# A change to a kernel

A Trainium2 kernel in raw Bass. Each change is traced through the code before it is run; then its result is given, and at the end why.

## The inputs

The reference program's inputs, by name, type and shape:

~~~text
x: float32 [32, 112, 512]
ctx_512: float32 [32, 375, 128]
L0_xattn_Wq: float32 [512, 512]
L0_xattn_Wkv_expand: float32 [1024, 128]
L0_xattn_Wout: float32 [512, 512]
L0_ffn_gate_w: float32 [8, 512]
L0_ffn_expert_fc1: float32 [8, 352, 512]
L0_ffn_expert_fc2: float32 [8, 352, 512]
L0_ffn_expert_proj: float32 [8, 512, 352]
L0_ffn_shared_fc1: float32 [1408, 512]
L0_ffn_shared_fc2: float32 [1408, 512]
L0_ffn_shared_proj: float32 [512, 1408]
L0_ffn_shared_gate_w: float32 [1, 512]
~~~

## The kernel

This version passes the check below. Parts that the changes do not touch are left out, as marked.

~~~python
from contextlib import ExitStack
import numpy as np
import concourse.bass as bass
from concourse import mybir
F32 = mybir.dt.float32
F32R = mybir.dt.float32r
BF16 = mybir.dt.bfloat16
I32 = mybir.dt.int32
ALU = mybir.AluOpType
ACT = mybir.ActivationFunctionType
AX = mybir.AxisListType
P = 128
SEQ = 112
C = 512
KC = C // P
HEADS = 16
HD = C // HEADS
LAT = 128
EXPERTS = 8
TB = 4
GT = TB * SEQ
HT = GT // 2
# ... lines 23 to 25 left out
F_AT = (0, P, FE - P)
FC = len(F_AT)
ROUND = 9
# ... lines 29 to 49 stand in the diff
class Turns:
    def __init__(self, batches):
        self.batches = batches
# ... lines 53 to 63 stand in the diff
    def bank(self, stage, part=0):
        return next(bank for key, _, bank in TURNS if key[1:] == (stage, part))
def build_program(nc, x, xT, ctxT, wq, wkv, wout, gates, w_experts, w_shared, out):
    NB = x.shape[0]
    NG = NB // TB
    NTOK = NB * SEQ
    TILES = (2 * NTOK + EXPERTS * (P - 1)) // P
    ROUNDS = TILES // ROUND
    PAIRS, SINGLES = 4 * ROUNDS, ROUNDS
# ... lines 73 to 78 left out
    WJ = 2 * KC * FE + FC * C
    WS = (2 * KC + 4) * P
    ctx = ExitStack()
    with ctx:
        def sem(name):
            return ctx.enter_context(nc.semaphore(name))
        def keep(name, shape, dt=F32):
            return ctx.enter_context(nc.sbuf_tensor(name, shape, dt))
# ... lines 87 to 92 left out
        psum = ctx.enter_context(nc.psum_tensor("psum", [P, 8, 512], F32))
        def bank(b, rows=P, cols=512):
            return psum[0:rows, b, 0:cols]
        ident = keep("ident", [P, P])
# ... lines 97 to 102 left out
        def sa(name, shape, dt=F32):
            return phase_a.enter_context(nc.sbuf_tensor(name, shape, dt))
        wq_hi, wq_lo = sa("wq_hi", [P, KC, C], F32R), sa("wq_lo", [P, KC, C], F32R)
        wkv_hi, wkv_lo = sa("wkv_hi", [P, 2 * C], F32R), sa("wkv_lo", [P, 2 * C], F32R)
        xT_hi1, xT_lo1 = sa("xT_hi1", [P, KC, GT], F32R), sa("xT_lo1", [P, KC, GT], F32R)
        ctx_in = sa("ctx_in", [LAT, GT])
# ... lines 109 to 117 stand in the diff
        zero_ids = sa("zero_ids", [P, SLOTS // P], I32)
        gates_sb = sa("gates_sb", [P, KC, EXPERTS + 1])
        before_f = sa("before_f", [SEQ, SEQ])
        ones_f = sa("ones_f", [SEQ, P])
        neg_half = sa("neg_half", [SEQ, 1])
        list_at = sa("list_at", [P, TB, EXPERTS])
# ... lines 124 to 130 stand in the diff
        xn2 = sa("xn2", [SEQ, 2, C])
        xn2T = sa("xn2T", [P, 2, KC, SEQ])
# ... lines 133 to 146 left out
        jb = {n: sa("jb_" + n, [P, EXPERTS]) for n in
              ("total", "begin", "begin2", "end2", "at", "late", "odd_at", "from_pair", "from_odd", "pair", "odd", "tile")}
        spilled = sa("spilled", [P, 1])
        tile_cols = sa("tile_cols", [P, 2])
        v_sb = sa("v_sb", [SEQ, 2, C])
# ... lines 152 to 156 left out
        rinvT = sa("rinvT", [P, KC * SEQ])
        attnT = sa("attnT", [P, KC * SEQ])
# ... lines 159 to 165 stand in the diff
        phase_a.close()
        phase_c = ExitStack()
        def sc(name, shape, dt=F32):
            return phase_c.enter_context(nc.sbuf_tensor(name, shape, dt))
        y_c = [sc(f"y_c{i}", [P, C]) for i in range(3)]
        wj_hi1, wj_lo1 = sc("wj_hi1", [P, WJ], F32R), sc("wj_lo1", [P, WJ], F32R)
        xg = [sc(f"xg{i}", [P, C]) for i in range(3)]
# ... lines 173 to 176 left out
        base0 = sc("base0", [P, SB, C])
# ... lines 178 to 185 left out
        def s0(name, shape, dt=F32):
            return phase_b0.enter_context(nc.sbuf_tensor(name, shape, dt))
# ... lines 188 to 197 left out
        def sb(name, shape, dt=F32):
            return phase_b.enter_context(nc.sbuf_tensor(name, shape, dt))
        base = sb("base", [P, SB, C])
# ... lines 201 to 204 left out
        routed = sb("routed", [P, 2, 2, C])
# ... lines 206 to 212 left out
        ws_hi, ws_lo = [[ws_first[part][:, :]] + [ws_rest[part][:, i, :] for i in range(SC - 1)] for part in range(2)]
        phase_b.close()
# ... lines 215 to 228 stand in the diff
        xn2_stored = [sem(f"xn2_stored{i}") for i in range(2)]
        xn2T_stored = [sem(f"xn2T_stored{i}") for i in range(2)]
        filled = {b: sem(f"filled{b}") for b in range(4, 8)}
        emptied = {b: sem(f"emptied{b}") for b in range(4, 8)}
        w_fc_loaded = [sem(f"w_fc_loaded{i}") for i in range(3)]
        w_pj_loaded = [sem(f"w_pj_loaded{i}") for i in range(3)]
        ids_loaded = [sem(f"ids_loaded{i}") for i in range(3)]
        gathered = [sem(f"gathered{i}") for i in range(3)]
        y_stored = [sem(f"y_stored{i}") for i in range(3)]
        CN = ("wc_hi_made wc_split xT_done gT_hi_made gT_split h1_done silu_made h2_done h_made "
              "hT_done hT_hi_made hT_split y_done y_emptied phase_c_done").split()
        S.update({n: sem(n) for n in CN})
# ... lines 241 to 243 left out
        S.update({n: sem(n) for n in BN})
# ... lines 245 to 348 left out
        HALVES = ((0, 1), (2, 3))
        turns = Turns(NB)
        nth, there = turns.nth, turns.there
# ... lines 352 to 361 left out
        def wait_filled(eng, g, j, stage, part=0):
            eng.wait_ge(filled[turns.bank(stage, part)], nth(g, j, stage, part))
        def wait_emptied(eng, g, j, stage, part=0):
            eng.wait_ge(emptied[turns.bank(stage, part)], nth(g, j, stage, part))
# ... lines 366 to 376 left out
        def settled(eng):
            eng.sem_inc(S["waits_over"], 1)
        def is_first(g):
            return isinstance(g, int) and g == 0
# ... lines 381 to 389 left out
        def queries_ready(eng, g, j, m):
            if not is_first(g):
                wait_emptied(eng, g - 1, m, "q")
            elif j == 0:
                wait_emptied(eng, 0, -1, "q0", m // 2)
            else:
                wait_emptied(eng, 0, m // 2, "q0", 2 + m // 2)
        def before(g, n):
            return not isinstance(g, int) or g < n
        x_tok = x.rearrange("b s c -> s b c")
# ... lines 400 to 406 left out
        def _(sp):
            def load_xT(t):
                if t >= TB:
# ... lines 410 to 431 stand in the diff
                sp.dma_start(w0_raw[i], w_shared[i]).then_inc(w0_loaded[i], 16)
            def load_chunk0(c):
# ... lines 434 to 443 left out
            def body(g):
                for j in range(TB):
# ... lines 446 to 465 left out
                    if there(g, j, 3):
                        sp.wait_ge(S["xn2_ready"], t - 2)
                        sp.dma_start(normed_rows[bass.ds(t - 3, 1)].rearrange("a s c -> (a s) c"),
                                     xn2[:, (j + 1) % 2, :]).then_inc(xn2_stored[(j + 1) % 2], 16)
                        wait_emptied(sp, g, j, "normT")
                        sp.dma_start(normedT_cols[bass.ds(t - 3, 1)].rearrange("a p k s -> (a p) k s"),
# ... lines 472 to 481 stand in the diff
                                 route_of(g - 1)[:, :, :]).then_inc(S["route_stored"], 16)
            groups(body)
            for c in TAIL_CHUNKS:
                load_chunk0(c)
            def expert_of(q, m):
                settled(sp)
                at = 2 * PAIRS + q if m == 4 else 8 * q + 2 * m
                return sp.value_load(tiles_i[0:1, 0, bass.ds(at, 1)], min_val=0, max_val=EXPERTS - 1)
# ... lines 490 to 513 left out
            def load_ids(q, k):
# ... lines 515 to 520 left out
                at = 8 * q + k if k < 8 else 2 * PAIRS + q if k == 8 else 8 * (q + 1) + k - ROUND
                row = sp.value_load(tiles_i[0:1, 1, bass.ds(at, 1)], min_val=0, max_val=SLOTS // P - 1)
                sp.dma_start(tile_ids[:, k % ROUND:k % ROUND + 1], lists_of[bass.ds(row, 1)].rearrange("a p j -> (a p) j")).then_inc(ids_loaded[b], 16)
            def store_y(q, k):
                if is_tile(q, k):
                    at = 8 * (q - 1) + k + ROUND if k < -1 else 2 * PAIRS + q - 1 if k == -1 else 8 * q + k if k < 8 else 2 * PAIRS + q
# ... lines 527 to 543 left out
            def slot(q, k):
# ... lines 545 to 632 left out
        def _(pe):
            def product(out_ap, pairs):
                n, last = 0, 3 * len(pairs) - 1
                for (ah, al), (bh, bl) in pairs:
                    for u, v in ((ah, bh), (ah, bl), (al, bh)):
                        mm = pe.matmul(out_ap, u, v, start=(n == 0), stop=(n == last))
                        n += 1
                return mm
            def take(g, j, stage, part=0):
                count = nth(g, j, stage, part) - 1
                b = turns.bank(stage, part)
                at_least(pe, emptied[b], count)
                return b
            def weight_means():
                pe.wait_ge(S["mean_step"], 1)
                pe.wait_ge(w_loaded[1], 16)
                for k in range(KC):
                    mm = pe.matmul(bank(0), mean_f[:, :], wq_raw[:, k, :], start=(k == 0), stop=(k == KC - 1))
                mm.then_inc(S["mean_step"], 1)
            def keys(b, ms, at, to):
                for i, m in enumerate(ms):
                    cols = slice(m * P, (m + 1) * P)
                    mm = product(psum[:, b, i * HT:(i + 1) * HT], [((wkv_hi[:, cols], wkv_lo[:, cols]), (ctx_hi[:, at:to], ctx_lo[:, at:to]))])
                mm.then_inc(filled[b], 1)
            def queries(b, g, ms, at, to):
                n = to - at
                for i, m in enumerate(ms):
                    cols = slice(m * P, (m + 1) * P)
# ... lines 661 to 678 stand in the diff
                if there(g, j, -TB):
                    pe.wait_ge(S["xT_split"], TB * (g + 2))
                    queries(take(g, j, "q"), g + 1, (j,), 0, GT)
                if there(g, j, -2):
                    pe.wait_ge(S["ctx_split"], halves_split(g, j))
                    keys(take(g, j, "k"), HALVES[j % 2], at, to)
# ... lines 685 to 697 left out
            def project0(c):
# ... lines 699 to 703 left out
                for j in range(SB):
                    tok = slice(j * P, (j + 1) * P)
                    a_hi, a_lo = hs0_hi[:, c % 2, tok], hs0_lo[:, c % 2, tok]
                    for q, (u, v) in enumerate(((a_hi, w_hi), (a_hi, w_lo), (a_lo, w_hi))):
                        mm = pe.matmul(bank(j), u, v, start=(c == 0 and q == 0), stop=(c == SC - 1 and q == 2))
                mm.then_inc(S["proj0_done"], 1)
            def ranks(g, j):
# ... lines 711 to 713 left out
                b = take(g, j, "rank")
                pe.matmul(bank(b, SEQ, TB * EXPERTS), before_f[:, :], rt["pick"][:, :, :].rearrange("p b e -> p (b e)"), start=True, stop=False)
                pe.matmul(bank(b, SEQ, TB * EXPERTS), ones_f[:, 0:SEQ], chosen[:, 0:TB, :].rearrange("p b e -> p (b e)"),
                          start=False, stop=True).then_inc(filled[b], 1)
            def step(g, j):
                t = g * TB + j
                tok = slice(j * SEQ, (j + 1) * SEQ)
# ... lines 721 to 726 stand in the diff
                            pe.wait_ge(S["exp_done"], 2 * (t - 1) + i + 1)
                        elif i == 0:
                            pe.wait_ge(S["consts_copied"], 2)
                        settled(pe)
                        for b in range(4):
                            for r in HALVES[i]:
                                rows = slice(r * HD, (r + 1) * HD)
                                at, to = b * HD, min((b + 1) * HD, SEQ)
                                pe.matmul(psum[at:to, r, 0:TB * SEQ], ident_r[rows, r * HD:r * HD + to - at], mask_r[rows, b, :],
                                          start=True, stop=False)
                    for m in range(KC):
                        if j == 0 or (is_first(g) and j == 2 and m % 2 == 0):
# ... lines 739 to 741 left out
                        for r in range(4):
                            rows = slice(r * HD, (r + 1) * HD)
                            mm = pe.matmul(psum[0:SEQ, r, m * SEQ:(m + 1) * SEQ], qT[g % 2][rows, m, tok], kT[rows, m, tok],
                                           start=False, stop=(m == KC - 1))
                    mm.then_inc(S["scores_done"], 1)
                if there(g, j, 1):
                    pe.wait_ge(S["exp_done"], 2 * t)
                    for i in range(4):
                        b = take(g, j, "probsT", i)
                        for r in range(4):
                            mm = pe.transpose(psum[0:SEQ, b, r * SEQ:(r + 1) * SEQ],
                                              probs[:, (j + 1) % 2, 4 * r + i, :], ident[0:SEQ, 0:SEQ])
                        mm.then_inc(filled[b], 1)
                if there(g, j, 1):
                    pe.wait_ge(S["rinv_spread"], t)
                    b = take(g, j, "sumT")
                    for m in range(KC):
                        mm = pe.transpose(psum[:, b, m * SEQ:(m + 1) * SEQ], rinv_wide[:, 4 * m:4 * m + 4, :].rearrange("s h d -> s (h d)"),
                                          ident[0:SEQ, 0:SEQ])
                    mm.then_inc(filled[b], 1)
                if there(g, j, 1):
                    wait_emptied(pe, g, j - 1, "value")
                    b = take(g, j, "outT")
                    for m in range(KC):
                        wait_emptied(pe, g, j, "probsT", m)
                        for r in range(4):
                            h = 4 * m + r
                            mm = pe.matmul(psum[r * HD:(r + 1) * HD, b, m * SEQ:(m + 1) * SEQ], v_sb[:, (j + 1) % 2, h * HD:(h + 1) * HD],
                                           probsT[:, h, :], start=True, stop=True)
                    mm.then_inc(filled[b], 1)
                def normT():
                    if there(g, j, 3):
                        pe.wait_ge(S["xn2_ready"], t - 2)
                        b = take(g, j, "normT")
                        for k in range(KC):
                            mm = pe.transpose(psum[:, b, k * SEQ:(k + 1) * SEQ], xn2[:, (j + 1) % 2, k * P:(k + 1) * P], ident[0:SEQ, 0:SEQ])
# ... lines 778 to 794 left out
                if there(g, j, 3):
# ... lines 796 to 799 left out
                    for k in range(KC):
                        mm = pe.matmul(bank(b, SEQ, EXPERTS + 1), xn2T[:, (j + 1) % 2, k, :], gates_sb[:, k, :],
# ... lines 802 to 815 left out
            for c in TAIL_CHUNKS:
                hidden0(c)
                if c == TAIL_CHUNKS[0]:
                    pe.wait_ge(S["table_step"], TABLE_STEPS - 1)
                    for i in range(2):
                        mm = pe.matmul(psum[0:1, 6, i * TILES:(i + 1) * TILES], tile_cols[0:TILES, i:i + 1], ident[0:TILES, 0:TILES], start=True, stop=True)
                    mm.then_inc(S["table_step"], 1)
                project0(c - 1)
            def tokens(q, k):
# ... lines 825 to 828 left out
                for c in range(KC):
                    mm = pe.transpose(psum[:, XT_BANK, c * P:(c + 1) * P], xg[b][:, c * P:(c + 1) * P], ident[:, :])
# ... lines 831 to 844 left out
            def rows_up(q, k):
# ... lines 846 to 848 left out
                for i, at in enumerate(F_AT):
                    mm = pe.transpose(psum[:, HT_BANK, i * P:(i + 1) * P], h_c[:, at:at + P], ident[:, :])
# ... lines 851 to 866 left out
            def slot(q, k):
# ... lines 868 to 903 left out
            def project_s(g, i):
# ... lines 905 to 911 left out
                for j in range(SB):
                    tok = slice(j * P, (j + 1) * P)
                    a_hi, a_lo = hs_hi[:, i % 2, tok], hs_lo[:, i % 2, tok]
                    for q, (u, v) in enumerate(((a_hi, w_hi), (a_hi, w_lo), (a_lo, w_hi))):
                        mm = pe.matmul(bank(j), u, v, start=(i == 0 and q == 0), stop=(i == SC - 1 and q == 2))
# ... lines 917 to 927 left out
        def _(act):
            def weights_hi(n):
                raw, hi, _ = SPLITS[n][1:]
                if SPLITS[n][0] == 1:
                    act.wait_ge(S["wq_centred"], n)
                else:
                    act.wait_ge(w_loaded[SPLITS[n][0]], 16)
                act.activation(hi, raw, ACT.Copy).then_inc(S["w_hi_made"], 1)
# ... lines 936 to 939 left out
            def evacuate(g, j, stage, part, dst, ms, at, to):
                b = turns.bank(stage, part)
                wait_filled(act, g, j, stage, part)
                act.activation(dst[:, ms[0]:ms[-1] + 1, at:to], bank(b, P, GT).rearrange("p (m s) -> p m s", m=len(ms)),
                               ACT.Copy).then_inc(emptied[b], 1)
            def first_front():
                for t in range(2):
                    x_hi(t)
                weights_hi(0)
                weights_hi(1)
                weights_hi(2)
                for i in range(2):
# ... lines 952 to 963 stand in the diff
            def pj0_high(c):
                act.activation(pj0_hi[:, c % 3, :], w0_raw[c % 2][:, 2 * KC * P:WS], ACT.Copy).then_inc(S["pj0_hi_made"], 1)
# ... lines 966 to 977 left out
            def body(g):
                if is_first(g):
                    first_front()
                for j in range(TB):
                    t = g * TB + j
                    def rinv_to_rows():
# ... lines 984 to 987 left out
                        act.activation(rinvT[:, :], bank(b, P, GT), ACT.Copy).then_inc(emptied[b], 1)
                    if there(g, j, 0):
                        b = turns.bank("value")
                        wait_filled(act, g, j, "value")
                        act.activation(v_sb[:, j % 2, :], bank(b, SEQ), ACT.Copy).then_inc(emptied[b], 1)
                    if there(g, j, 1):
                        for i in range(4):
                            b = turns.bank("probsT", i)
                            wait_filled(act, g, j, "probsT", i)
                            act.activation(probsT[:, 4 * i:4 * i + 4, :].rearrange("s h q -> s (h q)"), bank(b, SEQ, GT), ACT.Copy).then_inc(emptied[b], 1)
                        if not there(g, j, 0):
                            rinv_to_rows()
                    if there(g, j, 0):
                        at_least(act, S["rinv_made"], t - 1)
                        for i in range(2):
                            act.wait_ge(S["max_made"], 2 * t + i + 1)
# ... lines 1004 to 1010 stand in the diff
                                rinv_to_rows()
                    if there(g, j, 1):
# ... lines 1013 to 1020 left out
                            fc0_high(0)
                    if j == TB - 1 and there(g, 0, 4):
# ... lines 1023 to 1032 stand in the diff
                        x_hi(t + 2 * TB)
                    if isinstance(g, int) and g >= NG:
                        if g == NG and j == 0:
# ... lines 1036 to 1073 left out
            def slot(q, k):
# ... lines 1075 to 1120 left out
        def _(pool):
# ... lines 1122 to 1130 left out
            def late_consts():
# ... lines 1132 to 1137 left out
                pool.iota(token_last[:, :], pattern=[[SEQ, TB]], base=(NG - 1) * GT, channel_multiplier=1).then_inc(S["consts_made"], 1)
# ... lines 1139 to 1141 left out
            pool.memset(mean_f[:, :], 1.0 / C).then_inc(S["mean_step"], 1)
            pool.memset(neg_half[:, :], -0.5).then_inc(S["consts_made"], 1)
            pool.memset(ident[:, :], 0.0).then_inc(S["pow_step"], 1)
            pool.wait_ge(S["pow_step"], 1)
# ... lines 1146 to 1158 stand in the diff
                    wait_filled(pool, g - 1, 2 * half + 1, "value")
                pool.wait_ge(S["ctx_loaded"], 16 * (g + 1))
                settled(pool)
                pool.tensor_scalar(ctx_hi[:, at:to], ctx_in[:, at:to], 1.0, 0.0, ALU.mult, ALU.add).then_inc(S["ctx_hi_made"], 1)
                pool.wait_ge(S["ctx_hi_made"], n)
                pool.tensor_tensor(ctx_lo[:, at:to], ctx_in[:, at:to], ctx_hi[:, at:to].bitcast(F32), ALU.subtract).then_inc(S["ctx_split"], 1)
            def scatter(n, items):
                pool.wait_ge(S["slots_ready"], n)
                settled(pool)
# ... lines 1168 to 1171 left out
            def move_ids(n):
                pool.wait_ge(S["lists_stored"], 16 * 2 * TB * n)
# ... lines 1174 to 1184 stand in the diff
                    t = g * TB + j
                    if there(g, j, 1):
# ... lines 1187 to 1189 left out
                        settled(pool)
                        pool.tensor_copy(rinv_wide[:, :, :], rinv[:, :].unsqueeze(2).to_broadcast([SEQ, HEADS, HD])).then_inc(S["rinv_spread"], 1)
                    if there(g, j, 3):
                        inverse_root(mv2, rs2, (j + 1) % 2, "stats2", "rstd2_made", t - 2)
# ... lines 1194 to 1196 left out
                        pool.wait_ge(S["rstd2_made"], 2 * (t - 2))
                        settled(pool)
                        pool.tensor_scalar(xn2[:, (j + 1) % 2, :], x1[:, (j + 1) % 2, :], mv2[:, (j + 1) % 2, 0:1], rs2[:, (j + 1) % 2, 1:2],
                                           ALU.subtract, ALU.mult).then_inc(S["xn2_ready"], 1)
                    if j == 0 and before(g, NG):
# ... lines 1202 to 1209 stand in the diff
                                pool.wait_ge(S["lists_zeroed"], 16)
                            else:
# ... lines 1212 to 1259 left out
            def shared_body(g):
                for b in range(SB):
                    at_least(pool, S["routed_added"], 2 * (SB * g + b - 1))
                    pool.wait_ge(S["slot_b_made"], g + 1)
                    settled(pool)
# ... lines 1265 to 1269 left out
        def _(dve):
            CONSTS = 2 + 4 * EXPERTS + 1 + 2 * STEPS + 1
            def stats(src, stat, mv, slot, raw_sem, done_sem, n):
                at_least(dve, S[done_sem], n - 1)
                dve.bn_stats(stat[:, :], src).then_inc(S[raw_sem], 1)
                dve.wait_ge(S[raw_sem], n)
                settled(dve)
# ... lines 1277 to 1284 stand in the diff
                dve.tensor_tensor(wq_raw[:, :, cols], wq_raw[:, :, cols], bank(0)[:, cols].unsqueeze(1).to_broadcast([P, KC, C // 2]),
                                  ALU.subtract).then_inc(S["wq_centred"], 1)
            def weights_lo(n):
                _, raw, hi, lo = SPLITS[n]
                dve.wait_ge(S["w_hi_made"], n + 1)
                dve.tensor_tensor(lo, raw, hi.bitcast(F32), ALU.subtract).then_inc(S["w_split"], 1)
            def x_lo(t):
                cols = slice(t % TB * SEQ, (t % TB + 1) * SEQ)
                dve.wait_ge(S["xT_hi_made"], t + 1)
                dve.tensor_tensor(xT_lo[t // TB % 2][:, :, cols], xT_raw[:, t % TB, :, :],
                                  xT_hi[t // TB % 2][:, :, cols].bitcast(F32), ALU.subtract).then_inc(S["xT_split"], 1)
            def mask_copies():
                dve.wait_ge(S["consts_made"], 6)
                dve.tensor_copy(ident_r[:, :], ident[:, :]).then_inc(S["consts_copied"], 1)
                dve.tensor_copy(mask_r[:, :, :].rearrange("p b (t s) -> p b t s", t=TB),
                                mask_f[:, :, 0:SEQ].unsqueeze(2).to_broadcast([P, 4, TB, SEQ])).then_inc(S["consts_copied"], 1)
            def late_consts():
                for e in range(EXPERTS):
                    dve.memset(prefer[:, :, e:e + 1], float(EXPERTS - e)).then_inc(S["consts_copied"], 1)
                    dve.memset(list_at[:, :, e:e + 1], float(e * LIST)).then_inc(S["consts_copied"], 1)
                    dve.memset(expert_no[:, e:e + 1], float(e)).then_inc(S["consts_copied"], 1)
                    dve.memset(expert_at[:, e:e + 1], float(e * LIST // P)).then_inc(S["consts_copied"], 1)
                dve.memset(chosen[:, :, :], 0.0).then_inc(S["consts_copied"], 1)
                for c in range(STEPS):
                    for half in range(2):
# ... lines 1310 to 1327 stand in the diff
            def rows_copy(g, j):
                t = g * TB + j
                if there(g, j, 3):
# ... lines 1331 to 1333 left out
                    b = turns.bank("normT")
                    wait_filled(dve, g, j, "normT")
                    dve.tensor_copy(xn2T[:, (j + 1) % 2, :, :].rearrange("p k s -> p (k s)"), bank(b, P, GT)).then_inc(emptied[b], 1)
            def logits_out(g, j):
                if there(g, j, 3):
                    at_least(dve, S["router_z"], 2 * (g - 1) if j < 3 else 2 * g)
                    b = turns.bank("router")
                    wait_filled(dve, g, j, "router")
                    dve.tensor_copy(logits[:, (j + 1) % TB, :], bank(b, SEQ, EXPERTS + 1)).then_inc(emptied[b], 1)
                if j == 2 and routes(g):
# ... lines 1344 to 1346 left out
                    dve.tensor_tensor(rt["rank"][:, :, :], bank(b, SEQ, TB * EXPERTS).rearrange("s (b e) -> s b e", b=TB),
                                      list_at[0:SEQ, :, :], ALU.add).then_inc(emptied[b], 1)
# ... lines 1349 to 1358 left out
            def step(g, j):
                t = g * TB + j
                if there(g, j, 1):
                    dve.wait_ge(S["exp_done"], 2 * t)
# ... lines 1363 to 1376 stand in the diff
                    n0_low(j - 1)
                if is_late(g, 2) and not is_late(g) and j == 2:
# ... lines 1379 to 1386 stand in the diff
                    x_lo(t + 2 * TB - 1)
                if there(g, j, 1):
                    at_least(dve, S["attnT_split"], t - 1)
                    b = turns.bank("outT")
                    wait_emptied(dve, g, j, "sumT")
                    wait_filled(dve, g, j, "outT")
                    dve.tensor_tensor(attnT[:, :], bank(b, P, GT), rinvT[:, :], ALU.mult).then_inc(emptied[b], 1)
                if there(g, j, 2):
# ... lines 1395 to 1397 left out
                    at_least(dve, S["xn2_ready"], t - 3)
                    b = turns.bank("proj")
                    wait_filled(dve, g, j, "proj")
                    dve.tensor_tensor(x1[:, j % 2, :], bank(b, SEQ), x_res[:, j % 2, :], ALU.add).then_inc(emptied[b], 1)
# ... lines 1402 to 1405 left out
                if there(g, j, 2):
                    wait_emptied(dve, g, j, "proj")
                    stats(x1[:, j % 2, :], stat2, mv2, j % 2, "stat2_raw", "stats2", t - 1)
                if there(g, j, 1):
                    dve.wait_ge(S["attnT_hi_made"], t)
# ... lines 1411 to 1416 stand in the diff
                count = [0]
                def link(ins):
# ... lines 1419 to 1423 left out
            def spread(v):
                return v.unsqueeze(2).to_broadcast(wide)
# ... lines 1426 to 1493 left out
                link(dve.tensor_scalar(jb["at"][:, :], ends[:, :, 0], spilled[:, 0:1], 2.0 * PAIRS - 1, ALU.add, ALU.add))
# ... lines 1495 to 1499 left out
                link(dve.tensor_tensor(jb["at"][:, :], jb["at"][:, :], jb["tile"][:, :], ALU.add))
# ... lines 1501 to 1517 left out
                dve.tensor_tensor(jb["at"][:, :], jb["at"][:, :], jb["end2"][:, :], ALU.subtract).then_inc(S["place_step"], 1)
                dve.wait_ge(S["place_step"], 3)
                dve.tensor_scalar(last_by[:, :], jb["at"][:, :], float(P), None, ALU.mult).then_inc(S["place_step"], 1)
# ... lines 1521 to 1597 left out
            def slot(q, k):
# ... lines 1599 to 1702 left out
    x, ctx, wq, wkv, wout, gate, e1, e2, ep, s1, s2, sp, sg = f
# ... lines 1704 to 1710 left out
        for i, at in enumerate(F_AT):
# ... lines 1712 to 1735 left out
~~~

## The check

Each version is built for the chip and then run in the instruction-level simulator with its race detector on. The run must end, and the outputs must be finite and agree with the reference within bounds. A version can fail by a data race, a semaphore race, a deadlock, NaN or inf, wrong values, a read of memory that it has not written, or a refusal by the build. The simulator fills memory that was never written with NaN and refuses most reads of bytes that still belong to an earlier tile.

## Change 1, to the kernel above

~~~diff
--- before.py
+++ after.py
@@ -29,21 +29,25 @@
 FS = 1408
 SC = FS // P
 EPS = 1e-5
-MASKED = -1.0e36
+MASKED = -3.0e38
 SCALE = HD ** -0.5
 def at_least(eng, sem, count):
     if isinstance(count, int) and count <= 0:
         return
     eng.wait_ge(sem, count)
 TURNS = [((-1, stage, k), 0, bank) for stage, k, bank in
-         (("k0", 0, 6), ("k0", 1, 7), ("q0", 0, 5), ("q0", 1, 4))]
+         (("k0", 0, 6), ("k0", 1, 7), ("root0", 0, 6), ("q0", 0, 5), ("q0", 1, 4))]
 for _j in range(TB):
     TURNS += [((_j, "value", 0), 0, 4)]
+    if _j == 1:
+        TURNS += [((_j, "root1", 0), None, 6)]
     TURNS += [((_j, "probsT", k), 1, (7, 5, 4, 6)[k]) for k in range(4)]
     TURNS += [((_j, "sumT", 0), 1, 5), ((_j, "outT", 0), 1, 7),
               ((_j, "normT", 0), 3, 6), ((_j, "proj", 0), 2, 4), ((_j, "router", 0), 3, 6)]
     if _j == 2:
         TURNS += [((_j, "rank", 0), 2 * TB, 4)]
+    if _j == 0:
+        TURNS += [((_j, "root", 0), "next", 6)]
     if _j < 2:
         TURNS += [((_j, "q0", 2 + _j), None, 6)]
     TURNS += [((_j, "q", 0), -TB, 5), ((_j, "k", 0), -2, 7)]
@@ -53,11 +57,13 @@
     def there(self, g, j, lag):
         if j < 0 or lag is None:
             return g == 0
+        if lag == "next":
+            return g >= 1 and (g + 1) * TB < self.batches
         return 0 <= g * TB + j - lag < self.batches
     def of(self, g, b):
         return [key for key, lag, bank in TURNS if bank == b and self.there(g, key[0], lag)]
     def nth(self, g, j, stage, part=0):
-        if stage not in ("k0", "q0") and j < 0:
+        if stage not in ("k0", "q0", "root0") and j < 0:
             g, j = g - 1, j + TB
         b = self.bank(stage, part)
         return sum(len(self.of(i, b)) for i in range(g)) + self.of(g, b).index((j, stage, part)) + 1
@@ -109,9 +115,11 @@
         ctx_hi, ctx_lo = sa("ctx_hi", [LAT, GT], F32R), sa("ctx_lo", [LAT, GT], F32R)
         qT, kT = [sa(f"qT{i}", [P, KC, GT]) for i in range(2)], sa("kT", [P, KC, GT])
         mask_f = qT[0]
-        x_in = sa("x_in", [SEQ, TB, C])
+        x_in = sa("x_in", [SEQ, 2, C])
         xT_raw = sa("xT_raw", [P, TB, KC, SEQ])
         mean_f = sa("mean_f", [P, P])
+        root_wide = sa("root_wide", [SEQ, TB, P])
+        rootT = [sa(f"rootT{i}", [P, GT]) for i in range(2)]
         wkv_raw = sa("wkv_raw", [P, 2 * C])
         mask_r = sa("mask_r", [P, 4, TB * SEQ], BF16)
         ident_r = sa("ident_r", [P, P], BF16)
@@ -124,7 +132,7 @@
         token_id = sa("token_id", [SEQ, TB], I32)
         stat1, stat2 = sa("stat1", [SEQ, 6]), sa("stat2", [SEQ, 6])
         mv1, mv2 = sa("mv1", [SEQ, 2, 2]), sa("mv2", [SEQ, 2, 2])
-        rs1, rs2 = sa("rs1", [SEQ, 2, 2]), sa("rs2", [SEQ, 2, 2])
+        rs1, rs2 = sa("rs1", [SEQ, TB, 2]), sa("rs2", [SEQ, 2, 2])
         smax = sa("smax", [SEQ, 4, 4])
         minus_max = sa("minus_max", [SEQ, 4, 4])
         x1 = sa("x1", [SEQ, 2, C])
@@ -159,7 +167,7 @@
         aT_hi, aT_lo = sa("aT_hi", [P, 2, KC, SEQ], F32R), sa("aT_lo", [P, 2, KC, SEQ], F32R)
         x_res = sa("x_res", [SEQ, 2, C])
         wout_hi, wout_lo = sa("wout_hi", [P, KC, C], F32R), sa("wout_lo", [P, KC, C], F32R)
-        sa("gap_a", [P, 464])
+        sa("gap_a", [P, 72])
         n0_hi, n0_lo = sa("n0_hi", [P, KC, ST], F32R), sa("n0_lo", [P, KC, ST], F32R)
         xT_hi, xT_lo = [n0_hi[:, :, 0:GT], xT_hi1[:, :, :]], [n0_lo[:, :, 0:GT], xT_lo1[:, :, :]]
         fc0_first = [sa(n, [P, 2 * KC * P], F32R) for n in ("fc0_hi0", "fc0_lo0")]
@@ -215,14 +223,14 @@
         names = (
             "w_hi_made w_split gates_loaded consts_made consts_copied lists_zeroed "
             "ctx_loaded ctx_hi_made ctx_split "
-            "mean_step wq_centred xT_split stats1 rstd1_made stats2 rstd2_made xn2_ready "
+            "mean_step wq_centred xT_split roots_spread stats1 rstd1_made stats2 rstd2_made xn2_ready "
             "smax_made max_made scores_done exp_done xT_hi_made attnT_hi_made attnT_split rinv_made rinv_spread "
             "router_z router_exp choice_step choice_ready slot_step slots_ready lists_stored ids_moved stat1_raw stat2_raw z_step "
             "route_stored table_step place_step table_ready pow_step "
             "waits_over phase_a_done").split()
         S = {n: sem(n) for n in names}
         w_loaded = [sem(f"w_loaded{n}") for n in range(3)]
-        x_loaded = [sem(f"x_loaded{j}") for j in range(TB)]
+        x_loaded = [sem(f"x_loaded{j}") for j in range(2)]
         xT_loaded = [sem(f"xT_loaded{j}") for j in range(TB)]
         xres_loaded = [sem(f"xres_loaded{i}") for i in range(2)]
         x1_stored = [sem(f"x1_stored{i}") for i in range(2)]
@@ -410,22 +418,25 @@
                     sp.wait_ge(S["xT_split"], t - TB + 1)
                 sp.dma_start(xT_raw[:, t % TB, :, :], xT[t]).then_inc(xT_loaded[t % TB], 16)
             def load_x(t):
-                if t >= TB:
-                    sp.wait_ge(S["stats1"], t - TB + 1)
-                sp.dma_start(x_in[:, t % TB, :], x_tok[:, t, :]).then_inc(x_loaded[t % TB], 16)
+                if t >= 2:
+                    sp.wait_ge(S["stats1"], t - 1)
+                sp.dma_start(x_in[:, t % 2, :], x_tok[:, t, :]).then_inc(x_loaded[t % 2], 16)
             sp.dma_start(WEIGHTS[1][1], WEIGHTS[1][0]).then_inc(w_loaded[1], 16)
+            for t in range(2):
+                load_x(t)
+                load_xT(t)
             sp.dma_start(ctx_in[:, :], ctxT[0]).then_inc(S["ctx_loaded"], 16)
-            load_xT(0)
-            load_xT(1)
             sp.dma_start(WEIGHTS[0][1], WEIGHTS[0][0]).then_inc(w_loaded[0], 16)
-            load_x(0)
             for t in range(2, TB):
+                load_x(t)
+                load_xT(t)
+            for t in range(TB, 2 * TB):
                 load_xT(t)
             sp.dma_start(WEIGHTS[2][1], WEIGHTS[2][0]).then_inc(w_loaded[2], 16)
             sp.dma_start(gates_sb[:, :, :].rearrange("p k e -> p (k e)"), gates).then_inc(S["gates_loaded"], 16)
-            for t in range(1, TB):
+            for t in range(TB, 2 * TB + 1):
                 load_x(t)
-            for t in range(TB, 2 * TB):
+            for t in range(2 * TB, 2 * TB + 2):
                 load_xT(t)
             sp.wait_ge(S["w_split"], 4)
             for i in range(2):
@@ -472,10 +483,10 @@
                                      xn2T[:, (j + 1) % 2, :, :]).then_inc(xn2T_stored[(j + 1) % 2], 16)
                     if isinstance(g, int) and g >= NG:
                         tail_loads(g, j)
-                    if there(g, j, -2 * TB):
-                        load_xT(t + 2 * TB)
-                    if there(g, j, -TB):
-                        load_x(t + TB)
+                    if there(g, j, -2 * TB - 2):
+                        load_xT(t + 2 * TB + 2)
+                    if there(g, j, -2 * TB - 1):
+                        load_x(t + 2 * TB + 1)
                 if routes(g):
                     sp.wait_ge(S["slots_ready"], g - 1)
                     sp.dma_start(route_rows[bass.ds(g - 2, 1)].rearrange("a s b f -> (a s) b f"),
@@ -661,18 +672,27 @@
                     mm = product(psum[:, b, i * n:(i + 1) * n], [((wq_hi[:, k, cols], wq_lo[:, k, cols]), (xT_hi[g % 2][:, k, at:to], xT_lo[g % 2][:, k, at:to]))
                                                                  for k in range(KC)])
                 mm.then_inc(filled[b], 1)
+            def roots(g, j, stage):
+                pe.wait_ge(S["roots_spread"], 1 if j < 0 else g + 2)
+                b = take(g, j, stage)
+                for i in range(TB):
+                    mm = pe.transpose(psum[:, b, i * SEQ:(i + 1) * SEQ], root_wide[:, i, :], ident[0:SEQ, 0:SEQ])
+                mm.then_inc(filled[b], 1)
             def first_front():
                 weight_means()
                 pe.wait_ge(S["w_split"], 1)
                 pe.wait_ge(S["ctx_split"], 1)
                 for i in range(2):
                     keys(take(0, -1, "k0", i), HALVES[i], 0, HT)
+                roots(0, -1, "root0")
                 pe.wait_ge(S["xT_split"], 2)
                 for i in range(2):
                     pe.wait_ge(S["w_split"], 2 + i)
                     queries(take(0, -1, "q0", i), 0, HALVES[i], 0, HT)
             def next_front(g, j):
                 at, to = half_of(j)
+                if j == 0 and there(g, j, "next"):
+                    roots(g, j, "root")
                 if is_first(g) and j < 2:
                     pe.wait_ge(S["xT_split"], TB)
                     queries(take(0, j, "q0", 2 + j), 0, HALVES[j], HT, GT)
@@ -721,6 +741,8 @@
                 if there(g, j, 0):
                     b = take(g, j, "value")
                     product(bank(b, SEQ), [((ctx_hi[:, tok], ctx_lo[:, tok]), (wkv_hi[:, C:2 * C], wkv_lo[:, C:2 * C]))]).then_inc(filled[b], 1)
+                if is_first(g) and j == 1:
+                    roots(g, j, "root1")
                 if there(g, j, 0):
                     for i in range(2):
                         if not (is_first(g) and j == 0):
@@ -952,12 +974,9 @@
                     evacuate(0, -1, "k0", i, kT, HALVES[i], 0, HT)
                 x_hi(2)
                 x_hi(3)
-                weights_hi(3)
-                act.wait_ge(S["consts_copied"], 2)
-                for i in range(2):
-                    evacuate(0, -1, "q0", i, qT[0], HALVES[i], 0, HT)
                 for t in range(TB, 2 * TB):
                     x_hi(t)
+                weights_hi(3)
             def fc0_high(c):
                 act.wait_ge(w0_loaded[c % 2], 16 * (c // 2 + 1))
                 act.activation(fc0_hi[c % 2], w0_raw[c % 2][:, 0:2 * KC * P], ACT.Copy).then_inc(S["fc0_hi_made"], 1)
@@ -1004,7 +1023,7 @@
                             for r in HALVES[i]:
                                 for m in range(KC):
                                     done = act.activation(probs[:, j % 2, 4 * r + m, :], psum[0:SEQ, r, m * SEQ:(m + 1) * SEQ], ACT.Exp,
-                                                          bias=minus_max[:, r, m:m + 1], scale=rs1[:, j % 2, 1:2],
+                                                          bias=minus_max[:, r, m:m + 1], scale=SCALE,
                                                           accum_out=rsum[:, j % 2, 4 * m + r:4 * m + r + 1])
                             done.then_inc(S["exp_done"], 1)
                             if i == 0 and there(g, j, 1):
@@ -1023,10 +1042,6 @@
                         act.wait_ge(S["router_z"], 2 * g)
                         act.activation(rt["e"][:, :, :], rt["z"][:, :, :], ACT.Exp).then_inc(S["router_exp"], 1)
                         act.activation(rt1["ge"][:, :], rt1["g"][:, :], ACT.Exp, scale=-1.0).then_inc(S["router_exp"], 1)
-                    if is_first(g) and j < 2:
-                        evacuate(0, j, "q0", 2 + j, qT[0], HALVES[j], HT, GT)
-                    if there(g, j, -TB):
-                        evacuate(g, j, "q", 0, qT[(g + 1) % 2], (j,), 0, GT)
                     if there(g, j, -2):
                         evacuate(g, j, "k", 0, kT, HALVES[j % 2], *half_of(j))
                     if there(g, j, -2 * TB):
@@ -1146,13 +1161,14 @@
             pool.affine_select(out=ident[:, :], in_=ident[:, :], compare_op=ALU.not_equal, fill=1.0, base=0,
                                pattern=[[-1, P]], channel_multiplier=1).then_inc(S["consts_made"], 1)
             pool.wait_ge(S["consts_made"], 2)
-            def inverse_root(mv, rs, slot, stats_sem, made_sem, n, times=1.0):
+            def inverse_root(mv, rs, slot, stats_sem, made_sem, n, to=None):
+                to = slot if to is None else to
                 at_least(pool, S[made_sem], 2 * n - 2)
                 pool.wait_ge(S[stats_sem], n)
                 settled(pool)
-                pool.tensor_scalar(rs[:, slot, 0:1], mv[:, slot, 1:2], EPS, times, ALU.add, ALU.mult).then_inc(S[made_sem], 1)
+                pool.tensor_scalar(rs[:, to, 0:1], mv[:, slot, 1:2], EPS, 1.0, ALU.add, ALU.mult).then_inc(S[made_sem], 1)
                 pool.wait_ge(S[made_sem], 2 * n - 1)
-                pool.tensor_tensor(rs[:, slot, 1:2], rs[:, slot, 0:1], neg_half[:, :], ALU.pow).then_inc(S[made_sem], 1)
+                pool.tensor_tensor(rs[:, to, 1:2], rs[:, to, 0:1], neg_half[:, :], ALU.pow).then_inc(S[made_sem], 1)
             def split_context(n, g, half):
                 at, to = half * HT, (half + 1) * HT
                 if not is_first(g):
@@ -1174,11 +1190,23 @@
                 settled(pool)
                 pool.tensor_scalar(token_id[:, :], token_id[:, :], float(GT), 1.0, ALU.add, ALU.mult).then_inc(S["ids_moved"], 1)
                 pool.wait_ge(S["ids_moved"], n)
-            def scaled_root(t):
-                inverse_root(mv1, rs1, t % 2, "stats1", "rstd1_made", t + 1, SCALE ** -2)
+            def row_root(t):
+                inverse_root(mv1, rs1, t % 2, "stats1", "rstd1_made", t + 1, t % TB)
+            def spread_roots(g):
+                if g == 1:
+                    wait_filled(pool, 0, -1, "root0")
+                elif g == 2:
+                    wait_filled(pool, 0, 1, "root1")
+                elif g > 2:
+                    wait_filled(pool, g - 2, 0, "root")
+                pool.wait_ge(S["rstd1_made"], 2 * TB * (g + 1))
+                settled(pool)
+                pool.tensor_copy(root_wide[:, :, :], rs1[:, :, 1].unsqueeze(2).to_broadcast([SEQ, TB, P])).then_inc(S["roots_spread"], 1)
             split_context(1, 0, 0)
+            for t in range(TB):
+                row_root(t)
+            spread_roots(0)
             mask_consts()
-            scaled_root(0)
             late_consts()
             def body(g):
                 for j in range(TB):
@@ -1202,8 +1230,14 @@
                         split_context(2 * g + 2, g, 1)
                     if j == 2 and before(g, NG - 1):
                         split_context(2 * g + 3, g + 1, 0)
-                    if there(g, j, -1):
-                        scaled_root(t + 1)
+                    if is_first(g) and j == 0:
+                        for n in range(TB, 2 * TB):
+                            row_root(n)
+                        spread_roots(1)
+                    if there(g, j, -2 * TB):
+                        row_root(t + 2 * TB)
+                    if j == TB - 1 and there(g, j, -2 * TB):
+                        spread_roots(g + 2)
                     if routes(g - 1) and before(g, NG + 1):
                         if j == 0:
                             if isinstance(g, int) and g == 3:
@@ -1277,8 +1311,8 @@
                 dve.bn_aggr(mv[:, slot, :], stat[:, :]).then_inc(S[done_sem], 1)
             def stats1(t):
                 at_least(dve, S["rstd1_made"], 2 * (t - 1))
-                dve.wait_ge(x_loaded[t % TB], 16 * (t // TB + 1))
-                stats(x_in[:, t % TB, :], stat1, mv1, t % 2, "stat1_raw", "stats1", t + 1)
+                dve.wait_ge(x_loaded[t % 2], 16 * (t // 2 + 1))
+                stats(x_in[:, t % 2, :], stat1, mv1, t % 2, "stat1_raw", "stats1", t + 1)
             def centre(half):
                 cols = slice(half * C // 2, (half + 1) * C // 2)
                 dve.wait_ge(S["mean_step"], 2)
@@ -1310,18 +1344,52 @@
                         dve.memset(steps_f[:, :, half, c:c + 1], float((2 * c + half) * P)).then_inc(S["consts_copied"], 1)
                 dve.wait_ge(S["consts_made"], 12)
                 dve.tensor_copy(tile_no[:, :], tile_no_i[:, :]).then_inc(S["consts_copied"], 1)
+            def roots_out(g, j, stage):
+                b = turns.bank(stage)
+                wait_filled(dve, g, j, stage)
+                dve.tensor_copy(rootT[0 if j < 0 else (g + 1) % 2][:, :], bank(b, P, GT)).then_inc(emptied[b], 1)
+            def first_queries(j, part):
+                at, to = (0, HT) if part < 2 else (HT, GT)
+                ms = HALVES[part % 2]
+                b = turns.bank("q0", part)
+                wait_filled(dve, 0, j, "q0", part)
+                dve.wait_ge(emptied[6], 2)
+                dve.tensor_tensor(qT[0][:, ms[0]:ms[-1] + 1, at:to], bank(b, P, GT).rearrange("p (m s) -> p m s", m=2),
+                                  rootT[0][:, at:to].unsqueeze(1).to_broadcast([P, 2, HT]), ALU.mult).then_inc(emptied[b], 1)
+            def queries_out(g, j):
+                b = turns.bank("q")
+                wait_filled(dve, g, j, "q")
+                if g:
+                    wait_emptied(dve, g, 0, "root")
+                else:
+                    wait_emptied(dve, 0, 1, "root1")
+                dve.tensor_tensor(qT[(g + 1) % 2][:, j, :], bank(b, P, GT), rootT[(g + 1) % 2][:, :], ALU.mult).then_inc(emptied[b], 1)
+            def step_before(g, j):
+                if is_first(g) and j in (1, 2):
+                    first_queries(j - 1, 1 + j)
+                if is_first(g) and j == 1:
+                    roots_out(0, 1, "root1")
+                if j and there(g, j - 1, -TB):
+                    if j == 1 and there(g, 0, "next"):
+                        roots_out(g, 0, "root")
+                    queries_out(g, j - 1)
             x_lo(0)
+            stats1(0)
             x_lo(1)
+            stats1(1)
             weights_lo(0)
+            stats1(2)
+            stats1(3)
             centre(0)
             centre(1)
             weights_lo(1)
             weights_lo(2)
-            mask_copies()
-            stats1(0)
             x_lo(2)
             x_lo(3)
-            weights_lo(3)
+            mask_copies()
+            roots_out(0, -1, "root0")
+            for i in range(2):
+                first_queries(-1, i)
             for t in range(TB, 2 * TB):
                 x_lo(t)
             SLOT_STEPS = 6
@@ -1363,14 +1431,14 @@
                     if there(g, j, 2):
                         dve.wait_ge(S["rinv_spread"], t - 1)
                     dve.reciprocal(rinv[:, :], rsum[:, (j + 1) % 2, :]).then_inc(S["rinv_made"], 1)
+                step_before(g, j)
                 if there(g, j, 0):
-                    dve.wait_ge(S["rstd1_made"], 2 * (t + 1))
                     dve.wait_ge(S["scores_done"], t + 1)
                     for i in range(2):
                         scores = psum[0:SEQ, 2 * i:2 * i + 2, 0:GT].rearrange("s r (m k) -> s r m k", m=4)
                         dve.tensor_reduce(smax[:, 2 * i:2 * i + 2, :], scores, AX.X, ALU.max).then_inc(S["smax_made"], 1)
                         dve.wait_ge(S["smax_made"], 2 * t + i + 1)
-                        dve.tensor_scalar(minus_max[:, 2 * i:2 * i + 2, :], smax[:, 2 * i:2 * i + 2, :], rs1[:, j % 2, 1:2], -1.0, ALU.mult, ALU.mult).then_inc(S["max_made"], 1)
+                        dve.tensor_scalar(minus_max[:, 2 * i:2 * i + 2, :], smax[:, 2 * i:2 * i + 2, :], -SCALE, None, ALU.mult).then_inc(S["max_made"], 1)
                 if is_late(g) and (g == NG - 1 or (g == NG and j == 0)):
                     choices(*((g, j - 1) if j else (g - 1, TB - 1)))
                 if is_late(g, 2) and not is_late(g) and j:
@@ -1379,8 +1447,12 @@
                     fc0_low(0)
                 if is_late(g) and g == NG - 1 and j == 0:
                     n0_low(3)
-                if there(g, j, -1):
-                    stats1(t + 1)
+                if is_first(g) and j == 0:
+                    for n in range(TB, 2 * TB):
+                        stats1(n)
+                    weights_lo(3)
+                if there(g, j, -2 * TB):
+                    stats1(t + 2 * TB)
                 if not is_late(g, 0):
                     rows_copy(g, j)
                 if there(g, j, 1 - 2 * TB) and t:
@@ -1411,6 +1483,8 @@
                     hi = aT_hi[:, (j + 1) % 2, :, :].rearrange("p k s -> p (k s)")
                     dve.tensor_tensor(aT_lo[:, (j + 1) % 2, :, :].rearrange("p k s -> p (k s)"), attnT[:, :],
                                       hi.bitcast(F32), ALU.subtract).then_inc(S["attnT_split"], 1)
+                if j == TB - 1 and there(g, j, -TB):
+                    queries_out(g, j)
                 if is_late(g, 0) or not is_late(g, 2) or (j < TB - 1 and not is_late(g)):
                     choices(g, j)
             def chain(sem_name, n0):
~~~

### Trace

1. Hunks in order.
   - `MASKED` goes from -1.0e36 to -3.0e38.
   - TURNS gains root0, root1 and root, all on bank 6. `there` gains the lag "next", and `nth` exempts root0.
   - x_in shrinks to 2 slots. root_wide and two rootT are new. rs1 gets 4 slots, and gap_a goes from 464 to 72.
   - roots_spread is new, and x_loaded drops to two.
   - SP's preload order and distances change.
   - PE gains `roots`.
   - ACT loses the q evacuations and the rs1 scale, and weights_hi(3) moves later.
   - Pool gains row_root and spread_roots.
   - DVE gains roots_out, first_queries and queries_out. stats1 runs ahead and weights_lo(3) moves into step(0,0).

2. Does -3.0e38 overflow? It is below the bf16 and fp32 maximum of about 3.4e38. Each masked score gets one product, ident_r (1) times mask_r, and the other terms are zero. A score of ordinary size keeps the sum finite. `scale=SCALE` is 0.177, which gives about -5.3e37, and exp gives 0. Closed.

3. Values: previously exp multiplied by rstd times SCALE. Now q is multiplied by rstd per token, and SCALE is applied to both the score and the maximum. root_wide[s,i,:] is rs1[s,i,1] repeated P times. Its transpose puts it at column i*112+s on all 128 partitions, matching qT's token columns. The bank holds 448 of 512 columns. Consistent.

4. Space: x_in -4096 bytes, root_wide +2048, rootT +3584, rs1 +16, gap_a -1568. The sum is -16 bytes, so there is no growth. The later-phase overlays are partly left out. The new buffers sit beside x_in, xT_raw and mean_f, which are front-end data.

5. Bank 6 in group 0. TURNS give k0=1, root0=2, q0 part 2=3, root1=4, probsT3 at j=1 =5, q0 part 3=6.
   - PE issues keys, roots root0, next_front(0,0), then in step(0,1) value, root1, scores and probsT, then next_front(0,1). This matches.
   - DVE step_before(0,1) empties 3, then 4. ACT empties 5. step_before(0,2) empties 6 ahead of DVE's scores_done wait, which PE's queries_ready needs.
   - Each `take` waits for every earlier emptying, so no two increments of emptied[6] can swap.

6. Start-up deadlock?
   - SP load_x(2) needs stats1>=1 and load_x(3) needs 2. DVE does x_lo(0), stats1(0), x_lo(1), stats1(1) on loads issued earlier.
   - stats1(2) needs rstd1_made>=2 and stats1(3) needs 4. Pool supplies them after split_context, whose ctx load precedes load_x(2).
   - load_xT(6) and (7) need xT_split 3 and 4. x_lo(2) and (3) follow weights_lo(2), and ACT reaches x_hi(2) after evacuating k0, which needs only w_split 1 and ctx_split 1.
   - WEIGHTS[2] comes after load_xT(7), and weights_hi(3) comes after x_hi(7). No cycle.

7. load_x(4..8) waits for stats1>=3..7. Counts 5 to 8 come in DVE step(0,0), which needs the first scores and no later SP load. stats1(5), (6) and (7) need rstd1_made 8, 10 and 12 from Pool body(0), j=0. load_x(8) needs 7 before stats1(8). SP's later `w_split` 4 is met by weights_lo(3), just before stats1(8). Closed.

8. Steady trip, t: SP loads xT(t+10) on xT_split>=t+7, given by DVE at t-1, and x(t+9) on stats1>=t+8, also given at t-1. stats1(t+8) uses the load from SP trip t-1. Slot t%2 is reused only after stats1(t-2), so the counts agree. The last trips are cut by matching `there` lags.

9. Pool reuse: spread_roots(1) reads rs1 column 1, then row_root(8) follows. Its first write is column 0, unread by the copy. Column 1 is written after waiting for count 17, from an instruction after the copy. root_wide index 1 waits for root0, index 2 for root1, index g for root(g-2,0). PE root at group g needs roots_spread g+2, supplied in group g-1, j=3. Closed.

10. mask_f is qT[0], and ACT's `consts_copied` wait left. Who orders the new write? DVE runs mask_copies, then roots_out, and first_queries waits emptied[6]>=2, roots_out's own increment, later in DVE order than the copies. The Trainium skill gives VectorE as strict FIFO. That wait also covers the read of rootT[0].

11. ACT no longer waits on q before x_hi(t+8) overwrites xT_hi[g%2]. The last reader is q(g-1,3). ACT at (g,0) first waits for value(g,0), a later PE matmul, and the Trainium skill states that matmuls complete in program order. In group 0, columns HT and up are rewritten at j=2, after value(0,2), which is later than both q0 halves. DVE's x_lo follows its own q waits.

12. qT[(g+1)%2] is rewritten from step_before(g,1). Its readers are the scores of g-1, and DVE already waited scores_done for them. PE reads group g+1 only after `wait_emptied(pe, g, m, "q")`. The last quarter is emptied at the end of step(g,3). rootT is written after its previous user two groups earlier. Closed.

13. Root at (g,0), g>=1, waits for router(g,0) on bank 6 to be emptied. The DVE call site of logits_out and PE's order of router against next_front are left out. choices(g,0) runs at the end of step(g,0) for g<=NG-2, ahead of step_before(g,1). The printed lines show no reversal, though this is the weakest point.

14. Operands: the query multiplies take one PSUM and one SBUF input and write SBUF. Pool touches only SBUF. fp32 transposes go to PSUM. weights_lo(3) precedes the attnT_split increments in DVE order, hence precedes projection. SP holds its later staging loads behind w_split 4.

15. Forecast: no printed line leads to a failure. The riskiest new access is first_queries writing over mask_f in qT[0], closed by the wait on emptied[6]>=2. The remaining doubt is a deadlock on bank 6 through the left-out router order, and overlays in later phases. A pass is expected.

Verdict before the run: it passes the check (chance of passing: 77 in 100).

### Result

The version passed the check. It also gave the right result on a Trainium2 chip.

## Why change 1 passed

A near version deadlocked:

~~~text
DeadlockException: Deadlock detected!
simulate(): machine quiescent with 27 timeline(s) still parked — deadlock:
  core 0 I-10118: parked on SemWait { wait: SyncWait { sync_type: semaphore, id: 165, ant_name: Some("filled7"), wait_mode: sem_ge_imm, wait_value: Some(3), wait_reg: None }, receive_overhead_ns: 8 }
  core 0 I-105: parked on SemWait { wait: SyncWait { sync_type: semaphore, id: 166, ant_name: Some("emptied4"), wait_mode: sem_ge_imm, wait_value: Some(7), wait_reg: None }, receive_overhead_ns: 0 }
[cut]
~~~

From that version to this one:

~~~diff
--- before.py
+++ after.py
@@ -40,4 +40,6 @@
 for _j in range(TB):
     TURNS += [((_j, "value", 0), 0, 4)]
+    if _j == 1:
+        TURNS += [((_j, "root1", 0), None, 6)]
     TURNS += [((_j, "probsT", k), 1, (7, 5, 4, 6)[k]) for k in range(4)]
     TURNS += [((_j, "sumT", 0), 1, 5), ((_j, "outT", 0), 1, 7),
@@ -47,6 +49,4 @@
     if _j == 0:
         TURNS += [((_j, "root", 0), "next", 6)]
-    if _j == 1:
-        TURNS += [((_j, "root1", 0), None, 6)]
     if _j < 2:
         TURNS += [((_j, "q0", 2 + _j), None, 6)]
~~~

The riskiest place is bank 6's turn order in group 0. `nth` takes its counts from TURNS, so TURNS must list the turns of each bank as PE issues them. This rule comes from the code.

PE issues root1 in `step(0, 1)`, after value and before the scores and probsT. Here TURNS gives k0=1, root0=2, q0 part 2=3, root1=4, probsT part 3=5, q0 part 3=6. So `take` waits for emptied6 at 3, which DVE's `first_queries(0, 2)` brings, and `roots_out(0, 1, "root1")` brings 4.

The near version lists root1 after probsT, so probsT part 3 is 4 and root1 is 5. PE then waits for emptied6 to reach 4 before root1. That emptying is ACT's copy of a probsT transpose which PE issues only after root1: a cycle.

The message fits. filled7 at 3 is k0 part 1, k at j=0, then probsT part 0 at j=1, for which ACT waits. emptied4 at 7 is proj at j=2, so that instruction is a downstream waiter. The printed lines of the message do not name PE's wait on emptied6, so that link is likely, from the code. This version passed the simulator and was right on the chip. The near version on a chip: not run.

The trace in hindsight. Step 5 decided it, with bank 6 recounted as 1 to 6 against PE's order. Step 6, "which needs only w_split 1 and ctx_split 1", is false: PE runs `weight_means()` before the keys, so k0 also needs mean_step 1 and `w_loaded[1]`. No cycle follows, since mean_step comes from Pool's memset and `WEIGHTS[1]` is SP's first load. Step 7, "8, 10 and 12 from Pool body(0)", is false for 8: `row_root(3)` supplies it before body(0). Step 13 rests on left-out router and `logits_out` call sites, and its bound for `choices` on the unprinted `is_late`; step 4 left the later overlays open. The pass settles both doubts for the tested run.

To carry over. When a change adds a turn on a shared PSUM bank whose wait counts come from a table, compare the entry's place in the table with the place where PE issues it, among the neighbouring turns of that bank.
